# A change to a kernel

A Trainium2 kernel in Tile. Each change is traced through the code before it is run; then its result is given, and at the end why.

## The inputs

From the reference program:

~~~python
kernel_name = 'mk_seq_postln_d1_jaxref_r4_c9e7ab'
_drawn_inputs = setup_inputs
def setup_inputs(seed: int=0):
    np.random.seed(seed)
    _w = jnp.asarray
    def _L0_attn_setup():
        import jax, jax.numpy as jnp
        import numpy as np
        B, T, D_MODEL, D_STATE = (8, 512, 256, 64)
        key = jax.random.key(seed)
        ks = jax.random.split(key, 11)
        def lecun(k, shape):
            fan_in = shape[0]
            return jax.random.normal(k, shape, jnp.float32) / jnp.sqrt(jnp.float32(fan_in))
        return {'x': jax.random.normal(ks[0], (B, T, D_MODEL), jnp.float32), 'W_in': lecun(ks[1], (D_MODEL, D_STATE)), 'b_in': jnp.zeros((D_STATE,), jnp.float32), 'W_gate': lecun(ks[2], (D_MODEL, D_MODEL)), 'b_gate': jnp.zeros((D_MODEL,), jnp.float32), 'A': lecun(ks[3], (D_STATE, D_STATE)), 'Bm': lecun(ks[4], (D_STATE, D_STATE)), 'C': lecun(ks[5], (D_MODEL, D_STATE)), 'D': lecun(ks[6], (D_MODEL, D_STATE)), 'W_out': lecun(ks[7], (D_MODEL, D_MODEL)), 'b_out': jnp.zeros((D_MODEL,), jnp.float32)}
    _L0_attn_in = _L0_attn_setup()
    def _L0_ffn_setup():
        import jax, jax.numpy as jnp
        import numpy as np
        def _binarize(w):
            alpha = jax.lax.stop_gradient(jnp.mean(jnp.abs(w), axis=1, keepdims=True))
            bw = alpha * jnp.sign(w)
            return w + jax.lax.stop_gradient(bw - w)
        key = jax.random.key(seed)
        k1, k2, k3, k4, k5 = jax.random.split(key, 5)
        D, H = (256, 1024)
        x = jax.random.normal(k1, (64, 196, D), dtype=jnp.float32)
        w1 = jax.random.normal(k2, (H, D), dtype=jnp.float32) * 0.02
        b1 = jax.random.normal(k3, (H,), dtype=jnp.float32) * 0.02
        w2 = jax.random.normal(k4, (D, H), dtype=jnp.float32) * 0.02
        b2 = jax.random.normal(k5, (D,), dtype=jnp.float32) * 0.02
        return {'x': x, 'w1': w1, 'b1': b1, 'w2': w2, 'b2': b2}
    _L0_ffn_in = _L0_ffn_setup()
    _d = {'L0_attn_x': _L0_attn_in['x'], 'L0_attn_W_in': _L0_attn_in['W_in'], 'L0_attn_b_in': _L0_attn_in['b_in'], 'L0_attn_W_gate': _L0_attn_in['W_gate'], 'L0_attn_b_gate': _L0_attn_in['b_gate'], 'L0_attn_A': _L0_attn_in['A'], 'L0_attn_Bm': _L0_attn_in['Bm'], 'L0_attn_C': _L0_attn_in['C'], 'L0_attn_D': _L0_attn_in['D'], 'L0_attn_W_out': _L0_attn_in['W_out'], 'L0_attn_b_out': _L0_attn_in['b_out'], 'L0_ffn_w1': _L0_ffn_in['w1'], 'L0_ffn_b1': _L0_ffn_in['b1'], 'L0_ffn_w2': _L0_ffn_in['w2'], 'L0_ffn_b2': _L0_ffn_in['b2']}
    _x0 = _d['L0_attn_x']
    _d['L0_attn_x'] = jax.random.normal(jax.random.fold_in(jax.random.key(seed), 1), (2, 4096, 256), dtype=_x0.dtype)
    del _x0
    return _d
def setup_inputs(seed=0):
    import zlib
    import numpy as np
    out = dict(_drawn_inputs(seed))
    spreads = {'L0_attn_b_in': (0.0, 0.52), 'L0_attn_b_gate': (0.0, 0.727), 'L0_attn_b_out': (0.0, 0.1)}
    factors = {'L0_ffn_b1': 8.0, 'L0_ffn_b2': 2.923}
    for name, (base, spread) in spreads.items():
        noise = np.random.default_rng([zlib.crc32(name.encode()), seed]).standard_normal(out[name].shape)
        drawn = base * np.exp(spread * noise) if base else spread * noise
        out[name] = jnp.asarray(drawn.astype(out[name].dtype))
    for name, factor in factors.items():
        out[name] = (out[name] * factor).astype(out[name].dtype)
    return out
~~~

## The kernel

This version passes the check below.

~~~python
from contextlib import ExitStack
import concourse.bass as bass
import concourse.tile as tile
from concourse import mybir
from concourse._compat import with_exitstack
from concourse.masks import make_identity
FP = mybir.dt.float32
FR = mybir.dt.float32r
I32 = mybir.dt.int32
AF = mybir.ActivationFunctionType
ALU = mybir.AluOpType
AX = mybir.AxisListType
PSUM = bass.MemoryType.PSUM
P = 128
B, T, DM, S, H = 2, 4096, 256, 64, 1024
KD = DM // P
KH = H // P
SEG = 64
L = T // SEG
WARM = 48
N = 512
HN = N // 2
SPC = N // SEG
NC = L // SPC
TB = N // P
EPS = 1e-5
TOL = 2.0**-20
TGB = 10
XTB = 7
OB = 1
ROWS = (slice(0, S), slice(S, P))
@with_exitstack
def gated_recurrence_then_binary_ffn(
    ctx: ExitStack,
    tc: tile.TileContext,
    x: bass.AP,
    xT: bass.AP,
    W_in: bass.AP,
    b_in: bass.AP,
    W_gate: bass.AP,
    b_gate: bass.AP,
    AB: bass.AP,
    CD: bass.AP,
    W_out: bass.AP,
    b_out: bass.AP,
    w1: bass.AP,
    w1T: bass.AP,
    b1: bass.AP,
    w2T: bass.AP,
    b2: bass.AP,
    out: bass.AP,
):
    nc = tc.nc
    cp = ctx.enter_context(tc.tile_pool(name="const", bufs=1))
    xp = ctx.enter_context(tc.tile_pool(name="xin", bufs=2))
    wk = ctx.enter_context(tc.tile_pool(name="work", bufs=2))
    sm = ctx.enter_context(tc.tile_pool(name="small", bufs=4))
    p_s = ctx.enter_context(tc.tile_pool(name="p_s", bufs=1, space=PSUM))
    p_m = ctx.enter_context(tc.tile_pool(name="p_m", bufs=1, space=PSUM))
    p_1 = ctx.enter_context(tc.tile_pool(name="p_1", bufs=3, space=PSUM))
    p_2 = ctx.enter_context(tc.tile_pool(name="p_2", bufs=1, space=PSUM))
    st = [cp.tile([P, L + 1, SEG], FP, name=f"st{b}") for b in range(B)]
    h_of = [st[b][ROWS[b]] for b in range(B)]
    u_of = [st[b][ROWS[1 - b]] for b in range(B)]
    w_in = cp.tile([P, KD, S], FP, name="w_in")
    ab = cp.tile([P, B, S], FP, name="ab")
    cd = cp.tile([P, B, DM], FP, name="cd")
    w_gate = cp.tile([P, KD, DM], FP, name="w_gate")
    w_out = cp.tile([P, KD, DM], FP, name="w_out")
    sg1 = cp.tile([P, KD, H], FR, name="sg1")
    sg2 = cp.tile([P, KH, DM], FR, name="sg2")
    bin_c = cp.tile([P, 1], FP, name="bin_c")
    bg_c = cp.tile([P, KD], FP, name="bg_c")
    b1_c = cp.tile([P, KH], FP, name="b1_c")
    al1 = cp.tile([P, KH], FP, name="al1")
    al2 = wk.tile([P, 2, DM], FP, tag="y", name="al2", bufs=1)
    bo_r = cp.tile([P, DM], FP, name="bo_r")
    b2_r = cp.tile([P, DM], FP, name="b2_r")
    al2_r = cp.tile([P, DM], FP, name="al2_r")
    ident = cp.tile([P, P], FP, name="ident")
    ones = cp.tile([P, P], FP, name="ones")
    neg_half = cp.tile([P, TB], FP, name="neg_half")
    cnt = cp.tile([P, 2], FP, name="cnt")
    flag = cp.tile([1, 1], I32, name="flag")
    x_tiles = {}
    def load_xT(b, c):
        t = xp.tile([P, KD, N], FP, tag="xt", name=f"xt{b}_{c}", bufs=XTB)
        nc.sync.dma_start(out=t, in_=xT[b, c])
        x_tiles[b, c] = t
    u_order = [(i + (L - WARM) // SPC) % NC for i in range(NC)]
    nc.scalar.dma_start(out=w_in, in_=W_in)
    load_xT(0, u_order[0])
    load_xT(1, u_order[0])
    nc.scalar.dma_start(out=bin_c, in_=b_in)
    nc.scalar.dma_start(out=ab, in_=AB)
    nc.scalar.dma_start(out=bg_c, in_=b_gate)
    nc.scalar.dma_start(out=w_gate, in_=W_gate)
    for b in range(B):
        nc.gpsimd.memset(h_of[b][:, L - WARM, :], 0.0)
        nc.gpsimd.memset(h_of[b][:, 0, 0:1], 0.0)
    nc.gpsimd.memset(ones, 1.0)
    nc.gpsimd.memset(neg_half, -0.5)
    make_identity(nc, ident)
    nc.vector.tensor_scalar(bg_c, bg_c, 0.5, None, ALU.mult)
    def u_chunk(c):
        ps = p_1.tile([P, N], FP, tag="h", name=f"ps_u{c}")
        for k in range(KD):
            for i in range(2):
                for b in range(B):
                    nc.tensor.matmul(
                        ps[ROWS[1 - b], bass.ts(i, HN)],
                        w_in[:, k, :],
                        x_tiles[b, c][:, k, bass.ts(i, HN)],
                        start=k == 0 and i == 0,
                        stop=k == KD - 1,
                        skip_group_check=True,
                    )
                if k == KD - 1 and i == 1:
                    for b in range(B):
                        r = ROWS[1 - b]
                        nc.vector.tensor_scalar(
                            u_of[b][:, bass.ts(c, SPC), :].rearrange("p j k -> p (j k)"),
                            ps[r, :],
                            bin_c[r, :],
                            None,
                            ALU.add,
                        )
                yield
    p_h = p_s.tile([P, SEG], FP, name="ps_s")
    def steps(j):
        for b in range(B):
            nc.tensor.matmul(
                p_h[ROWS[b], :], ab[:, b, :], st[b][:, j, :], start=True, stop=True
            )
        for b in range(B):
            nc.scalar.activation(h_of[b][:, j + 1, :], p_h[ROWS[b], :], AF.Tanh)
    def first_states():
        for b in range(B):
            nc.scalar.copy(h_of[b][:, 0, 1:SEG], h_of[b][:, L, 0 : SEG - 1])
    def compare():
        d = cp.tile([P, SEG - 1], FP, name="d")
        for b in range(B):
            r = ROWS[b]
            nc.vector.tensor_sub(d[r, :], h_of[b][:, L, 0 : SEG - 1], h_of[b][:, 0, 1:SEG])
        nc.vector.tensor_mul(d, d, d)
        nc.vector.tensor_scalar(d, d, TOL * TOL, None, ALU.is_le)
        nc.vector.tensor_reduce(cnt[:, 0:1], d, AX.X, ALU.add)
        ps = p_1.tile([P, N], FP, tag="h", name="ps_cnt")
        nc.tensor.matmul(ps[0:1, 0:1], ones[:, 0:1], cnt[:, 0:1], start=True, stop=True)
        nc.vector.tensor_copy(flag, ps[0:1, 0:1])
    def load_weights():
        nc.sync.dma_start(out=cd, in_=CD)
        nc.sync.dma_start(out=w_out, in_=W_out)
        nc.sync.dma_start(out=bo_r, in_=b_out.partition_broadcast(P))
        nc.sync.dma_start(out=b2_r, in_=b2.partition_broadcast(P))
        nc.sync.dma_start(out=b1_c, in_=b1)
        nc.vector.tensor_scalar(w_out, w_out, 0.5, None, ALU.mult)
        nc.vector.tensor_scalar(bo_r, bo_r, 0.5, None, ALU.mult)
    def signs(dst, src, nm):
        for i in range(2):
            neg = wk.tile([P, N], FP, tag="o", name=f"neg{nm}_{i}", bufs=1)
            nc.vector.tensor_scalar(neg, src[:, bass.ts(i, N)], 0.0, None, ALU.is_lt)
            nc.vector.scalar_tensor_tensor(
                dst[:, bass.ts(i, N)], src[:, bass.ts(i, N)], 0.0, neg, ALU.is_gt, ALU.subtract
            )
    def load_w1(i):
        half = slice(i * KH // 2, (i + 1) * KH // 2)
        t = wk.tile([P, KH // 2, DM], FP, tag="h", name=f"w1n{i}")
        nc.sync.dma_start(out=t, in_=w1[:, half, :])
        nc.vector.tensor_reduce(al1[:, half], t, AX.X, ALU.add, apply_absolute_value=True)
        nc.vector.tensor_scalar(al1[:, half], al1[:, half], 1.0 / DM, None, ALU.mult)
        t = wk.tile([P, H], FP, tag="h", name=f"w1t{i}")
        nc.sync.dma_start(out=t, in_=w1T[:, i, :])
        signs(sg1[:, i, :], t, f"a{i}")
    def load_w2(i):
        half = slice(i * KH // 2, (i + 1) * KH // 2)
        t = wk.tile([P, KH // 2, DM], FP, tag="h", name=f"w2t{i}")
        nc.sync.dma_start(out=t, in_=w2T[:, half, :])
        nc.vector.tensor_reduce(
            al2[:, i, :], t.rearrange("p j d -> p d j"), AX.X, ALU.add, apply_absolute_value=True
        )
        signs(
            sg2[:, half, :].rearrange("p j d -> p (j d)"), t.rearrange("p j d -> p (j d)"), f"b{i}"
        )
    def mean_w2():
        ps = p_1.tile([P, N], FP, tag="h", name="ps_al2")
        for i in range(2):
            nc.tensor.matmul(ps[:, :DM], ones, al2[:, i, :], start=i == 0, stop=i == 1)
        nc.vector.tensor_scalar(al2_r, ps[:, :DM], 1.0 / H, None, ALU.mult)
        yield
    def stats(r, name, blocks=range(TB)):
        cut = slice(blocks[0], blocks[-1] + 1)
        bs = sm.tile([P, TB, 6], FP, tag="bs", name=f"bs_{name}")
        mv = sm.tile([P, TB, 2], FP, tag="mv", name=f"mv_{name}")
        rs = sm.tile([P, TB], FP, tag="rs", name=f"rs_{name}")
        for i in blocks:
            nc.vector.bn_stats(bs[:, i, :], r[:, i, :])
        for i in blocks:
            nc.vector.bn_aggr(mv[:, i, :], bs[:, i, :])
        nc.vector.tensor_scalar(rs[:, cut], mv[:, cut, 1], EPS, None, ALU.add)
        nc.gpsimd.tensor_tensor(rs[:, cut], rs[:, cut], neg_half[:, cut], ALU.pow)
        return mv, rs
    class Chunk:
        def __init__(self, b, c, name, at=lambda a, b, c: a[b, c], x_tile=None):
            self.b, self.c, self.nm, self.at, self.xt = b, c, name, at, x_tile
        def load_x(self):
            self.xt = xp.tile([P, KD, N], FP, tag="xt", name=f"xt_{self.nm}", bufs=XTB)
            nc.sync.dma_start(out=self.xt, in_=self.at(xT, self.b, self.c))
        def load(self):
            b, c, nm = self.b, self.c, self.nm
            self.hu = xp.tile([P, N], FP, tag="hu", name=f"hu{nm}", bufs=3)
            for r, src in (
                (ROWS[b], h_of[b][:, bass.ds(c * SPC + 1, SPC), :]),
                (ROWS[1 - b], u_of[b][:, bass.ds(c * SPC, SPC), :]),
            ):
                nc.sync.dma_start(out=self.hu[r, :], in_=src.rearrange("p j k -> p (j k)"))
            self.xn = xp.tile([P, TB, DM], FP, tag="xn", name=f"xn{nm}", bufs=4)
            nc.sync.dma_start(out=self.xn, in_=self.at(x, b, c))
            nc.gpsimd.tensor_tensor(
                self.xn, self.xn, bo_r.unsqueeze(1).to_broadcast([P, TB, DM]), ALU.add
            )
        def gate(self):
            self.t = wk.tile([P, KD, N], FP, tag="tg", name=f"tg{self.nm}", bufs=TGB)
            for m in range(KD):
                ps = p_1.tile([P, N], FP, tag="h", name=f"ps_g{self.nm}_{m}")
                for k in range(KD):
                    for i in range(2):
                        nc.tensor.matmul(
                            ps[:, bass.ts(i, HN)],
                            w_gate[:, k, bass.ts(m, P)],
                            self.xt[:, k, bass.ts(i, HN)],
                            start=k == 0 and i == 0,
                            stop=k == KD - 1,
                            skip_group_check=True,
                        )
                        if k == KD - 1 and i == 1:
                            nc.scalar.activation(
                                self.t[:, m, :], ps, AF.Tanh, bias=bg_c[:, m : m + 1], scale=0.5
                            )
                        yield
        def mix(self):
            nm, xt_ = self.nm, self.xt
            ps = p_m.tile([P, KD, N], FP, tag="m", name=f"ps_y{nm}")
            for m in range(KD):
                nc.tensor.matmul(
                    ps[:, m, :], cd[:, self.b, bass.ts(m, P)], self.hu, start=True, stop=True
                )
                if m < KD - 1:
                    yield
            d = wk.tile([P, KD, N], FP, tag="y", name=f"d{nm}", bufs=1)
            nc.vector.tensor_sub(d, ps, xt_)
            nc.vector.scalar_tensor_tensor(d, self.t, 1.0, d, ALU.add, ALU.mult)
            y = self.y = self.t
            nc.vector.scalar_tensor_tensor(y, xt_, 2.0, d, ALU.mult, ALU.add)
            yield
        def project(self, half):
            nm = self.nm
            if half == 0:
                self.ps_z = p_m.tile([P, TB, DM], FP, tag="m", name=f"ps_z{nm}")
            last = (half + 1) * TB // 2 - 1
            for i in range(half * TB // 2, last + 1):
                for k in range(KD):
                    nc.tensor.matmul(
                        self.ps_z[:, i, :],
                        self.y[:, k, bass.ts(i, P)],
                        w_out[:, k, :],
                        start=k == 0,
                        stop=k == KD - 1,
                    )
                if i < last:
                    yield
            if half == 1:
                x1 = self.x1 = self.xn
                nc.vector.scalar_tensor_tensor(x1, self.xn, 2.0, self.ps_z, ALU.mult, ALU.add)
                self.st1 = stats(x1, f"a{nm}")
            yield
        def norm(self):
            mv, rs = self.st1
            nm = sm.tile([P, TB], FP, tag="nm", name=f"nm_{self.nm}")
            nc.vector.scalar_tensor_tensor(nm, mv[:, :, 0], -1.0, rs, ALU.mult, ALU.mult)
            for i in range(TB):
                r = self.x1[:, i, :]
                nc.scalar.activation(r, r, AF.Identity, bias=nm[:, i : i + 1], scale=rs[:, i : i + 1])
            yield
        def turn(self):
            nm = self.nm
            ps = p_m.tile([P, KD, N], FP, tag="m", name=f"ps_t{nm}")
            for k in range(KD):
                for i in range(TB):
                    nc.tensor.transpose(
                        ps[:, k, bass.ts(i, P)], self.x1[:, i, bass.ts(k, P)], ident
                    )
            self.hi = wk.tile([P, KD, N], FR, tag="xhi", name=f"xhi{nm}")
            self.lo = wk.tile([P, KD, N], FR, tag="xlo", name=f"xlo{nm}")
            nc.scalar.copy(self.hi, ps)
            nc.vector.tensor_sub(self.lo, ps, self.hi.bitcast(FP))
            nc.gpsimd.tensor_tensor(
                self.x1, self.x1, b2_r.unsqueeze(1).to_broadcast([P, TB, DM]), ALU.add
            )
            self.h = {}
            yield
        def up(self, g):
            nm = f"{self.nm}_{g}"
            h = wk.tile([P, 2, N], FP, tag="h", name=f"h{nm}")
            for i in range(2):
                j = 2 * g + i
                ps = p_1.tile([P, N], FP, tag="h", name=f"ps_h{nm}_{i}")
                for n, (k, part) in enumerate((k, p) for k in range(KD) for p in (self.hi, self.lo)):
                    nc.tensor.matmul(
                        ps,
                        sg1[:, k, bass.ts(j, P)],
                        part[:, k, :],
                        start=n == 0,
                        stop=n == 2 * KD - 1,
                    )
                nc.scalar.activation(
                    h[:, i, :],
                    ps,
                    AF.Gelu,
                    bias=b1_c[:, j : j + 1],
                    scale=al1[:, j : j + 1],
                )
                if i == 0:
                    yield
            hi = wk.tile([P, 2, N], FR, tag="hhi", name=f"hhi{nm}", bufs=3)
            lo = wk.tile([P, 2, N], FR, tag="hlo", name=f"hlo{nm}", bufs=3)
            nc.scalar.copy(hi, h)
            nc.vector.tensor_sub(lo, h, hi.bitcast(FP))
            self.h[g] = hi, lo
            yield
        def down_part(self, j, tb):
            for part in self.h[j // 2]:
                nc.tensor.matmul(
                    self.ps_o[:, tb, :],
                    part[:, j % 2, bass.ts(tb, P)],
                    sg2[:, j, :],
                    start=j == 0 and part is self.h[j // 2][0] and tb % 2 == 0,
                    stop=j == KH - 1 and part is self.h[j // 2][1],
                    skip_group_check=True,
                )
        def scale(self, blocks=range(TB)):
            cut = slice(blocks[0], blocks[-1] + 1)
            self.o = wk.tile([P, TB, DM], FP, tag="o", name=f"o{self.nm}_{blocks[0]}", bufs=OB)
            row = al2_r.unsqueeze(1).to_broadcast([P, len(blocks), DM])
            nc.vector.tensor_tensor(self.o[:, cut, :], self.ps_o[:, cut, :], row, ALU.mult)
        def add(self, blocks=range(TB)):
            cut = slice(blocks[0], blocks[-1] + 1)
            nc.vector.tensor_add(self.x1[:, cut, :], self.x1[:, cut, :], self.o[:, cut, :])
            self.st2 = stats(self.x1, f"b{self.nm}_{blocks[0]}", blocks)
            yield
        def store(self, blocks=range(TB)):
            cut = slice(blocks[0], blocks[-1] + 1)
            mv, rs = self.st2
            for i in blocks:
                r = self.x1[:, i, :]
                nc.vector.tensor_scalar(
                    r, r, mv[:, i, 0:1], rs[:, i : i + 1], ALU.subtract, ALU.mult
                )
            nc.sync.dma_start(
                out=self.at(out, self.b, self.c)[:, cut, :], in_=self.x1[:, cut, :]
            )
            yield
        def down(self, g):
            nm = self.nm
            if g == 0:
                self.ps_o = p_2.tile([P, TB, DM], FP, tag="o", name=f"ps_o{nm}")
            for i in range(2):
                for tb in range(TB):
                    self.down_part(2 * g + i, tb)
                if i == 0:
                    yield
            if g == KH // 2 - 1:
                self.scale()
            yield
        def down_end(self):
            for tb in range(TB):
                one = range(tb, tb + 1)
                for j in range(KH // 2, KH):
                    self.down_part(j, tb)
                if tb > 0:
                    yield from self.store(range(tb - 1, tb))
                self.scale(one)
                yield from self.add(one)
            yield from self.store(one)
        def redo(self):
            self.load_x()
            self.load()
            for what, n in (("gate", 0), ("mix", 0), ("project", 2), ("norm", 0), ("turn", 0)):
                for args in [(i,) for i in range(n)] or [()]:
                    for _ in getattr(self, what)(*args):
                        pass
            for g in range(KH // 2):
                for what in (self.up, self.down):
                    for _ in what(g):
                        pass
            for what in (self.add, self.store):
                for _ in what():
                    pass
    ch = [Chunk(b, c, f"{b}_{c}") for c in range(NC) for b in range(B)]
    COST = {"u": 450, "gate": 430, "mix": 860, "project": 860, "turn": 430, "up": 860, "down": 860}
    plan = [("warm", j) for j in range(L - WARM, L)] + [("main", j) for j in range(L)]
    done = 0
    since = 0
    have_u = 0
    def next_steps():
        nonlocal done, since
        kind, j = plan[done]
        if kind == "main" and j == 0:
            first_states()
        steps(j)
        done += 1
        since = 0
    def emit(what, pieces, pace):
        nonlocal since
        for _ in pieces:
            since += COST.get(what, 0)
            if since >= pace and done < min(have_u, len(plan)):
                next_steps()
    def do(i, what, *args, pace=2800):
        if not 0 <= i < len(ch):
            return
        if what == "load":
            need = WARM + (ch[i].c + 1) * SPC
            while done < need:
                next_steps()
            ch[i].load()
        elif what == "load_x":
            ch[i].load_x()
        else:
            emit(what, getattr(ch[i], what)(*args), pace)
    ET = mybir.EngineType
    early = [i for c in u_order for i in (2 * c, 2 * c + 1) if c < NC - 3]
    with tc.manual_schedule(engines={ET.PE, ET.Activation, ET.DVE}):
        gates = iter([piece for i in early for piece in [i] * 8])
        gens = {}
        def gate_pieces(n):
            for _ in range(n):
                i = next(gates, None)
                if i is None:
                    return
                if i not in gens:
                    ch[i].xt = x_tiles[ch[i].b, ch[i].c]
                    gens[i] = ch[i].gate()
                next(gens[i], None)
                yield
        for n, c in enumerate(u_order):
            if n + 1 < NC:
                for b in range(B):
                    load_xT(b, u_order[n + 1])
            if n == 1:
                load_weights()
            if 2 <= n < 6:
                load_w1(n - 2) if n < 4 else load_w2(n - 4)
            emit("u", u_chunk(c), 400)
            have_u += SPC if n < NC - 2 else 0
            if n == NC - 2:
                have_u = WARM + SPC
            if n == NC - 1:
                have_u = len(plan)
            emit("gate", gate_pieces((8, 8, 8, 8, 8, 6, 2, 8)[n]), 400)
        do(0, "load", pace=400)
        do(1, "load", pace=400)
        emit("gate", gate_pieces(4), 400)
        emit("", mean_w2(), 400)
        do(0, "mix", pace=800)
        emit("gate", gate_pieces(6), 400)
        do(0, "project", 0, pace=800)
        do(0, "project", 1, pace=800)
        emit("gate", gate_pieces(4), 400)
        do(1, "mix", pace=800)
        emit("gate", gate_pieces(5), 400)
        do(0, "norm")
        emit("gate", gate_pieces(5), 400)
        do(0, "turn", pace=800)
        do(2, "load", pace=800)
        do(0, "up", 0)
        do(1, "project", 0, pace=800)
        do(1, "project", 1, pace=800)
        for c in range(len(ch)):
            do(c + 4, "load_x")
            if c:
                do(c, "up", 0)
            do(c - 1, "down", 2)
            do(c + 3, "load")
            do(c + 1, "norm")
            do(c + 2, "mix")
            do(c, "up", 1)
            do(c - 1, "down", 3)
            do(c + 1, "turn")
            do(c - 1, "add")
            if c < 6:
                do(c + 10, "load_x")
                do(c + 10, "gate")
            do(c, "up", 2)
            do(c - 1, "store")
            do(c, "down", 0)
            do(c + 2, "project", 0)
            do(c, "up", 3)
            do(c, "down", 1)
            do(c + 2, "project", 1)
        do(len(ch) - 1, "down_end")
        while done < len(plan):
            next_steps()
        compare()
    hs = [cp.tile([P, L + 1], FP, name=f"hs{b}") for b in range(B)]
    met = nc.values_load(flag, min_val=0, max_val=B * S * (SEG - 1))
    with tc.If(met < B * S * (SEG - 1)):
        for b in range(B):
            nc.vector.memset(hs[b][ROWS[b], L : L + 1], 0.0)
        with tc.For_i(0, SEG, 1) as k:
            for b in range(B):
                nc.vector.tensor_copy(hs[b][ROWS[b], 0:1], hs[b][ROWS[b], L : L + 1])
                nc.vector.tensor_copy(
                    hs[b][ROWS[1 - b], 0:L].unsqueeze(2), u_of[b][:, 0:L, bass.ds(k, 1)]
                )
            for j in range(L):
                for b in range(B):
                    nc.tensor.matmul(
                        p_h[ROWS[b], 0:1], ab[:, b, :], hs[b][:, j : j + 1], start=True, stop=True
                    )
                for b in range(B):
                    nc.scalar.activation(hs[b][ROWS[b], j + 1 : j + 2], p_h[ROWS[b], 0:1], AF.Tanh)
            for b in range(B):
                nc.vector.tensor_copy(
                    h_of[b][:, 1 : L + 1, bass.ds(k, 1)], hs[b][ROWS[b], 1 : L + 1].unsqueeze(2)
                )
        for b in range(B):
            with tc.For_i(0, NC, 1) as c:
                again = Chunk(b, c, f"{b}_s", lambda a, b, c: a[b, bass.ds(c, 1)].squeeze(0))
                again.redo()
def kernel(**inputs):
    import numpy as np
    import concourse.bacc as bacc
    from concourse.bass_utils import run_bass_kernel_spmd
    v = {k.removeprefix("L0_"): np.asarray(a) for k, a in inputs.items()}
    rows = lambda a, n: np.ascontiguousarray(a.reshape(n, P, -1).transpose(1, 0, 2))
    both = lambda a, b: np.stack([np.concatenate([a, b], 0), np.concatenate([b, a], 0)], 1)
    xs = v["attn_x"].reshape(B, SEG, L, DM).transpose(0, 2, 1, 3).reshape(B, NC, N, DM)
    arrays = {
        "x": xs.reshape(B, NC, TB, P, DM).transpose(0, 1, 3, 2, 4),
        "xT": xs.reshape(B, NC, N, KD, P).transpose(0, 1, 4, 3, 2),
        "W_in": rows(v["attn_W_in"], KD),
        "b_in": np.concatenate([v["attn_b_in"]] * 2).reshape(P, 1),
        "W_gate": rows(v["attn_W_gate"], KD),
        "b_gate": v["attn_b_gate"].reshape(KD, P).T,
        "AB": both(v["attn_A"], v["attn_Bm"]),
        "CD": both(v["attn_C"].T, v["attn_D"].T),
        "W_out": rows(v["attn_W_out"], KD),
        "b_out": v["attn_b_out"],
        "w1": rows(v["ffn_w1"], KH),
        "w1T": rows(v["ffn_w1"].T, KD),
        "b1": v["ffn_b1"].reshape(KH, P).T,
        "w2T": rows(v["ffn_w2"].T, KH),
        "b2": v["ffn_b2"],
    }
    arrays = {f"in_{k}": np.ascontiguousarray(a) for k, a in arrays.items()}
    nc = bacc.Bacc("TRN2", target_bir_lowering=False, num_devices=1)
    args = [
        nc.dram_tensor(k, a.shape, mybir.dt.from_np(a.dtype), kind="ExternalInput").ap()
        for k, a in arrays.items()
    ]
    args.append(nc.dram_tensor("out_y", (B, NC, P, TB, DM), FP, kind="ExternalOutput").ap())
    with tile.TileContext(nc) as tc:
        gated_recurrence_then_binary_ffn(tc, *args)
    r = run_bass_kernel_spmd(nc, [arrays], core_ids=[0])
    y = r.results[0]["out_y"].transpose(0, 1, 3, 2, 4).reshape(B, L, SEG, DM)
    return np.ascontiguousarray(y.transpose(0, 2, 1, 3).reshape(B, T, DM))
~~~

## The check

Each version is built for the chip and then run in the instruction-level simulator with its race detector on. The run must end, and the outputs must be finite and agree with the reference within bounds. A version can fail by a data race, a semaphore race, a deadlock, NaN or inf, wrong values, a read of memory that it has not written, or a refusal by the build. The simulator fills memory that was never written with NaN and refuses most reads of bytes that still belong to an earlier tile. Tile gives a tile its slot at its first write; tiles of one tag take their slots in the order in which the code first writes them, while other ready work may be reordered; a deadlock over slots is found when the kernel is built. The race detector takes semaphore waits and drains, with what follows from them, as order. Queue order serves between TensorE's matmuls and transposes, except in the row-tile case below; on another engine it does not order a compute instruction's write after an earlier compute instruction's read, whatever the distance. It also counts as data races, when nothing orders them, two engines on one PSUM bank and 32-partition quadrant, reads included; two matmuls from different row tiles of one tiling mode into one bank and quadrant; and two Pool instructions in which different Q7 cores both read or both write the same 16 partitions, the cores being counted from each operand's start partition. A wait on an engine's compute instruction covers its earlier compute instructions. Most reads of SBUF or PSUM bytes last written under another tensor's name are refused, padding included.

## Change 1, to the kernel above

~~~diff
--- before.py
+++ after.py
@@ -84,13 +84,16 @@
     flag = cp.tile([1, 1], I32, name="flag")
     x_tiles = {}
     def load_xT(b, c):
-        t = xp.tile([P, KD, N], FP, tag="xt", name=f"xt{b}_{c}", bufs=XTB)
-        nc.sync.dma_start(out=t, in_=xT[b, c])
-        x_tiles[b, c] = t
+        x_tiles[b, c] = xp.tile([P, KD, N], FP, tag="xt", name=f"xt{b}_{c}", bufs=XTB)
+        nc.sync.dma_start(out=x_tiles[b, c], in_=xT[b, c])
     u_order = [(i + (L - WARM) // SPC) % NC for i in range(NC)]
     nc.scalar.dma_start(out=w_in, in_=W_in)
-    load_xT(0, u_order[0])
-    load_xT(1, u_order[0])
+    for k in range(KD):
+        for b in range(B):
+            c = u_order[0]
+            if k == 0:
+                x_tiles[b, c] = xp.tile([P, KD, N], FP, tag="xt", name=f"xt{b}_{c}", bufs=XTB)
+            nc.sync.dma_start(out=x_tiles[b, c][:, k, :], in_=xT[b, c][:, k, :])
     nc.scalar.dma_start(out=bin_c, in_=b_in)
     nc.scalar.dma_start(out=ab, in_=AB)
     nc.scalar.dma_start(out=bg_c, in_=b_gate)
@@ -154,34 +157,49 @@
         nc.sync.dma_start(out=bo_r, in_=b_out.partition_broadcast(P))
         nc.sync.dma_start(out=b2_r, in_=b2.partition_broadcast(P))
         nc.sync.dma_start(out=b1_c, in_=b1)
+    def halve_weights():
         nc.vector.tensor_scalar(w_out, w_out, 0.5, None, ALU.mult)
         nc.vector.tensor_scalar(bo_r, bo_r, 0.5, None, ALU.mult)
     def signs(dst, src, nm):
         for i in range(2):
-            neg = wk.tile([P, N], FP, tag="o", name=f"neg{nm}_{i}", bufs=1)
+            neg = wk.tile([P, N], FP, tag="xlo", name=f"neg{nm}_{i}")
             nc.vector.tensor_scalar(neg, src[:, bass.ts(i, N)], 0.0, None, ALU.is_lt)
             nc.vector.scalar_tensor_tensor(
                 dst[:, bass.ts(i, N)], src[:, bass.ts(i, N)], 0.0, neg, ALU.is_gt, ALU.subtract
             )
-    def load_w1(i):
-        half = slice(i * KH // 2, (i + 1) * KH // 2)
-        t = wk.tile([P, KH // 2, DM], FP, tag="h", name=f"w1n{i}")
-        nc.sync.dma_start(out=t, in_=w1[:, half, :])
-        nc.vector.tensor_reduce(al1[:, half], t, AX.X, ALU.add, apply_absolute_value=True)
-        nc.vector.tensor_scalar(al1[:, half], al1[:, half], 1.0 / DM, None, ALU.mult)
-        t = wk.tile([P, H], FP, tag="h", name=f"w1t{i}")
-        nc.sync.dma_start(out=t, in_=w1T[:, i, :])
-        signs(sg1[:, i, :], t, f"a{i}")
-    def load_w2(i):
-        half = slice(i * KH // 2, (i + 1) * KH // 2)
-        t = wk.tile([P, KH // 2, DM], FP, tag="h", name=f"w2t{i}")
-        nc.sync.dma_start(out=t, in_=w2T[:, half, :])
-        nc.vector.tensor_reduce(
-            al2[:, i, :], t.rearrange("p j d -> p d j"), AX.X, ALU.add, apply_absolute_value=True
-        )
-        signs(
-            sg2[:, half, :].rearrange("p j d -> p (j d)"), t.rearrange("p j d -> p (j d)"), f"b{i}"
-        )
+    w_tiles = {}
+    def load_w(n):
+        half = bass.ts(n % 2, KH // 2)
+        if n < 2:
+            t = wk.tile([P, H], FP, tag="h", name=f"w1t{n}")
+            nc.sync.dma_start(out=t, in_=w1T[:, n, :])
+            t2 = wk.tile([P, KH // 2, DM], FP, tag="o", name=f"w1n{n}", bufs=OB)
+            nc.sync.dma_start(out=t2, in_=w1[:, half, :])
+            w_tiles[n] = t, t2
+        else:
+            t = wk.tile([P, KH // 2, DM], FP, tag="h", name=f"w2t{n}")
+            nc.sync.dma_start(out=t, in_=w2T[:, half, :])
+            w_tiles[n] = t, None
+    def prepare_w(n):
+        half = bass.ts(n % 2, KH // 2)
+        t, t2 = w_tiles[n]
+        if n < 2:
+            nc.vector.tensor_reduce(al1[:, half], t2, AX.X, ALU.add, apply_absolute_value=True)
+            nc.vector.tensor_scalar(al1[:, half], al1[:, half], 1.0 / DM, None, ALU.mult)
+            signs(sg1[:, n, :], t, f"a{n}")
+        else:
+            nc.vector.tensor_reduce(
+                al2[:, n % 2, :],
+                t.rearrange("p j d -> p d j"),
+                AX.X,
+                ALU.add,
+                apply_absolute_value=True,
+            )
+            signs(
+                sg2[:, half, :].rearrange("p j d -> p (j d)"),
+                t.rearrange("p j d -> p (j d)"),
+                f"b{n}",
+            )
     def mean_w2():
         ps = p_1.tile([P, N], FP, tag="h", name="ps_al2")
         for i in range(2):
@@ -203,6 +221,7 @@
     class Chunk:
         def __init__(self, b, c, name, at=lambda a, b, c: a[b, c], x_tile=None):
             self.b, self.c, self.nm, self.at, self.xt = b, c, name, at, x_tile
+            self.borrow = False
         def load_x(self):
             self.xt = xp.tile([P, KD, N], FP, tag="xt", name=f"xt_{self.nm}", bufs=XTB)
             nc.sync.dma_start(out=self.xt, in_=self.at(xT, self.b, self.c))
@@ -220,7 +239,8 @@
                 self.xn, self.xn, bo_r.unsqueeze(1).to_broadcast([P, TB, DM]), ALU.add
             )
         def gate(self):
-            self.t = wk.tile([P, KD, N], FP, tag="tg", name=f"tg{self.nm}", bufs=TGB)
+            tag, bufs = ("hlo", 3) if self.borrow else ("tg", TGB)
+            self.t = wk.tile([P, KD, N], FP, tag=tag, name=f"tg{self.nm}", bufs=bufs)
             for m in range(KD):
                 ps = p_1.tile([P, N], FP, tag="h", name=f"ps_g{self.nm}_{m}")
                 for k in range(KD):
@@ -323,8 +343,12 @@
                 if i == 0:
                     yield
             hi = wk.tile([P, 2, N], FR, tag="hhi", name=f"hhi{nm}", bufs=3)
-            lo = wk.tile([P, 2, N], FR, tag="hlo", name=f"hlo{nm}", bufs=3)
             nc.scalar.copy(hi, h)
+            self.h[g] = h, hi
+            yield
+        def low(self, g):
+            h, hi = self.h[g]
+            lo = wk.tile([P, 2, N], FR, tag="hlo", name=f"hlo{self.nm}_{g}", bufs=3)
             nc.vector.tensor_sub(lo, h, hi.bitcast(FP))
             self.h[g] = hi, lo
             yield
@@ -348,9 +372,9 @@
             nc.vector.tensor_add(self.x1[:, cut, :], self.x1[:, cut, :], self.o[:, cut, :])
             self.st2 = stats(self.x1, f"b{self.nm}_{blocks[0]}", blocks)
             yield
-        def store(self, blocks=range(TB)):
+        def store(self, blocks=range(TB), of=None):
             cut = slice(blocks[0], blocks[-1] + 1)
-            mv, rs = self.st2
+            mv, rs = of or self.st2
             for i in blocks:
                 r = self.x1[:, i, :]
                 nc.vector.tensor_scalar(
@@ -377,10 +401,11 @@
                 one = range(tb, tb + 1)
                 for j in range(KH // 2, KH):
                     self.down_part(j, tb)
+                self.scale(one)
+                before = self.st2 if tb > 0 else None
+                yield from self.add(one)
                 if tb > 0:
-                    yield from self.store(range(tb - 1, tb))
-                self.scale(one)
-                yield from self.add(one)
+                    yield from self.store(range(tb - 1, tb), before)
             yield from self.store(one)
         def redo(self):
             self.load_x()
@@ -390,7 +415,7 @@
                     for _ in getattr(self, what)(*args):
                         pass
             for g in range(KH // 2):
-                for what in (self.up, self.down):
+                for what in (self.up, self.low, self.down):
                     for _ in what(g):
                         pass
             for what in (self.add, self.store):
@@ -403,20 +428,22 @@
     since = 0
     have_u = 0
     def next_steps():
-        nonlocal done, since
+        nonlocal done
         kind, j = plan[done]
         if kind == "main" and j == 0:
             first_states()
         steps(j)
         done += 1
-        since = 0
     def emit(what, pieces, pace):
         nonlocal since
         for _ in pieces:
             since += COST.get(what, 0)
-            if since >= pace and done < min(have_u, len(plan)):
-                next_steps()
+            if since >= pace:
+                since = min(since - pace, pace // 2)
+                if done < min(have_u, len(plan)):
+                    next_steps()
     def do(i, what, *args, pace=2800):
+        nonlocal since
         if not 0 <= i < len(ch):
             return
         if what == "load":
@@ -429,7 +456,8 @@
         else:
             emit(what, getattr(ch[i], what)(*args), pace)
     ET = mybir.EngineType
-    early = [i for c in u_order for i in (2 * c, 2 * c + 1) if c < NC - 3]
+    early = [2 * c + b for c in (2, 3, 4, 5, 0, 1) for b in range(B)]
+    ch[0].borrow = ch[1].borrow = True
     with tc.manual_schedule(engines={ET.PE, ET.Activation, ET.DVE}):
         gates = iter([piece for i in early for piece in [i] * 8])
         gens = {}
@@ -450,36 +478,41 @@
             if n == 1:
                 load_weights()
             if 2 <= n < 6:
-                load_w1(n - 2) if n < 4 else load_w2(n - 4)
-            emit("u", u_chunk(c), 400)
-            have_u += SPC if n < NC - 2 else 0
-            if n == NC - 2:
-                have_u = WARM + SPC
-            if n == NC - 1:
-                have_u = len(plan)
-            emit("gate", gate_pieces((8, 8, 8, 8, 8, 6, 2, 8)[n]), 400)
-        do(0, "load", pace=400)
-        do(1, "load", pace=400)
-        emit("gate", gate_pieces(4), 400)
+                load_w(n - 2)
+            emit("u", u_chunk(c), 730)
+            if n < NC - 2:
+                have_u += SPC
+            else:
+                have_u = WARM + SPC if n == NC - 2 else len(plan)
+            if n == 2:
+                halve_weights()
+            if 3 <= n < 7:
+                prepare_w(n - 3)
+            emit("gate", gate_pieces((10, 10, 10, 10, 10, 7, 7, 0)[n]), 730)
+        do(0, "load", pace=800)
+        do(1, "load", pace=800)
+        emit("gate", gate_pieces(8), 800)
         emit("", mean_w2(), 400)
         do(0, "mix", pace=800)
-        emit("gate", gate_pieces(6), 400)
+        emit("gate", gate_pieces(8), 800)
         do(0, "project", 0, pace=800)
         do(0, "project", 1, pace=800)
-        emit("gate", gate_pieces(4), 400)
+        emit("gate", gate_pieces(4), 800)
         do(1, "mix", pace=800)
-        emit("gate", gate_pieces(5), 400)
+        emit("gate", gate_pieces(6), 800)
         do(0, "norm")
-        emit("gate", gate_pieces(5), 400)
+        emit("gate", gate_pieces(6), 800)
         do(0, "turn", pace=800)
-        do(2, "load", pace=800)
         do(0, "up", 0)
-        do(1, "project", 0, pace=800)
-        do(1, "project", 1, pace=800)
+        do(1, "project", 0)
+        do(1, "project", 1)
+        do(0, "low", 0)
+        do(2, "load")
         for c in range(len(ch)):
             do(c + 4, "load_x")
             if c:
                 do(c, "up", 0)
+                do(c, "low", 0)
             do(c - 1, "down", 2)
             do(c + 3, "load")
             do(c + 1, "norm")
@@ -487,21 +520,24 @@
             do(c, "up", 1)
             do(c - 1, "down", 3)
             do(c + 1, "turn")
+            do(c, "low", 1)
             do(c - 1, "add")
-            if c < 6:
-                do(c + 10, "load_x")
-                do(c + 10, "gate")
+            if c < 4:
+                do(c + 12, "load_x")
+                do(c + 12, "gate")
             do(c, "up", 2)
+            do(c, "low", 2)
             do(c - 1, "store")
             do(c, "down", 0)
             do(c + 2, "project", 0)
             do(c, "up", 3)
             do(c, "down", 1)
+            do(c, "low", 3)
             do(c + 2, "project", 1)
+            if c == len(ch) - 4:
+                assert done == len(plan)
+                compare()
         do(len(ch) - 1, "down_end")
-        while done < len(plan):
-            next_steps()
-        compare()
     hs = [cp.tile([P, L + 1], FP, name=f"hs{b}") for b in range(B)]
     met = nc.values_load(flag, min_val=0, max_val=B * S * (SEG - 1))
     with tc.If(met < B * S * (SEG - 1)):
~~~

### Trace

1. Hunks in order.
 - `load_xT` writes straight into `x_tiles[b, c]`; the first two xt tiles load as two k-halves each.
 - `load_weights` splits off `halve_weights`; `neg` moves from tag "o" to "xlo".
 - `load_w1`/`load_w2` become `load_w` (DMAs; w1n now in tag "o") and `prepare_w` (DVE).
 - `Chunk.borrow` sends a gate tile to tag "hlo" (3 slots) instead of "tg" (`TGB` slots).
 - `up` loses its lo half to `low`; `store` takes `of`; `down_end` and `redo` follow.
 - `emit` carries `since` over; the paces change.
 - `early` becomes 12 chunks; chunks 0 and 1 borrow.
 - The prologue and main loop are reordered; the late gate becomes `c + 12` for `c < 4`.
 - `compare()` moves to c == 12 behind `assert done == len(plan)`.

2. First loads. Each of the two tiles is [P, 2, 512]; k=0 and k=1 slices are both written before `u_chunk(2)` reads either in full. Coverage is complete.

3. The assertion runs while the kernel is traced, so it comes before any scheduling. `len(plan)` is 48 + 64 = 112. At loop c = 12, `do(c + 3, "load")` loads chunk 15, whose `c` is 7: `need = WARM + (ch[i].c + 1) * SPC` = 48 + 64 = 112, and `while done < need: next_steps()` reaches it. The assertion holds.

4. xt slots, `XTB = 7`. `u_order` is 2,3,4,5,6,7,0,1. Gate pieces per trip are 10,10,10,10,10,7,7,0 = 64, which is chunks 4..11 at 8 pieces each.
 - Trip 0 finishes chunk 4; trip 1 chunk 5; trip 2 chunk 6; trip 3 chunks 7 and 8; trip 4 chunk 9; trip 5 chunk 10; trip 6 chunk 11.
 - Trip 2 loads the 7th and 8th tiles; the 8th takes chunk 4's slot, free since trip 0.
 - Trip 5 loads (0,0) and (1,0), the 13th and 14th; the 14th takes the slot of (0,5), which chunk 10's gate reads until trip 5. The first reader of the 14th is `u_chunk(0)` in trip 6. That gate needs no later load, so the sync DMA merely waits.
 - Trip 6 loads (0,1) and (1,1); the 15th takes the slot of (1,5), read by chunk 11's gate until trip 6, before `u_chunk(1)` in trip 7.
 No cycle arises on xt here.

5. Weight staging. Tag "h" has 2 slots: w1t0 (trip 2), w1t1 (trip 3), w2t2 (trip 4, after `prepare_w(0)` of trip 3). Tag "o" has one: w1n1 in trip 3 waits for the reduce in `prepare_w(0)` of the same trip, whose data came in trip 2. `w_out` and `bo_r` are loaded in trip 1 and halved in trip 2, before `project` or `load` uses them. `neg` needs 2 KiB in a 4 KiB "xlo" slot. Each wait points at work that can run.

6. hlo. Chunks 0 and 1 each take one of three 4 KiB slots; [P, KD, 512] equals lo's [P, 2, 512]. `low(0, 0)` takes the third, and comes after `project` of chunk 1, so by `low(0, 1)` both borrowed slots are released.

7. tg. Question: is a slot free for each late gate? `TGB = 10` stays. The early list is chunks 4,5,6,7,8,9,10,11,0,1,2,3. Chunks 0 and 1 borrow, leaving 4..11 (eight) and 2, 3 (two): ten tiles. The gate pieces after the u loop total 8+8+4+6+6 = 32, so chunks 0..3 are all gated before the main loop, and all ten tg slots are taken.

8. Releases. `mix` sets `y = self.y = self.t`, so a tg tile lives until `project(1)` of its chunk. Before the loop only chunks 0 and 1 are projected, and both sit in hlo. So no tg slot is released before c = 0.

9. Loop c = 0, in order: `up(0,1)`, `turn(1)`, `low(0,1)`, then `if c < 4` gives `ch[12].load_x` and `ch[12].gate`. Chunk 12 does not borrow; it is the eleventh tg tile. Its first write is the ScalarE Tanh into `self.t[:, 0, :]`. The earliest release is chunk 2's, by `do(c + 2, "project", 1)`, the last line of this same iteration. Chunk 4's is two trips later.

10. Question: can TensorE reach that project while ScalarE waits? PE, Activation and DVE are under `tc.manual_schedule`, so their order is as written. After the gate's matmuls on PE:
 - gate m=0 and m=1 take two of the three p_1 "h" banks, both waiting for the blocked Tanh;
 - `up(0, 2)` i=0 takes the third, and its Gelu stands behind the blocked Tanh on ScalarE;
 - `up(0, 2)` i=1 needs a fourth, so its matmul waits for a bank that only ScalarE can release.
 `project` of chunk 2 stands behind that matmul. Both orders are fixed by `tc.manual_schedule`, so neither passes the block.

11. Comparison with the passing code: there chunks 0 and 1 held tg slots and were projected before the loop, so the gate of chunk 10 at c = 0 took chunk 0's slot. Borrowing moved exactly those early releases out of tg, and the list of ten still fills it. The cycle is Tanh(12) → project(2) → p_1 bank → Tanh(12).

12. Remaining places. `store(..., before)` uses the earlier block's statistics from the `sm` pool of 4 slots, with at most two live. `down` at the last use reads `self.h[g]` only after `low`: for g=3, `low(c,3)` precedes `down(c,3)` in the next trip. `compare` at c = 12 follows all 112 steps, and its inputs are final.

13. Weighing: the tg cycle lies on every schedule that keeps the written engine order, and is met when slots are assigned, before any value is computed. Nothing earlier fails in tracing, as step 3 shows. The forecast is a deadlock over slots found by the build; the doubt is only whether the fixed engine order could be relaxed.

Verdict before the run: it deadlocks (chance of passing: 6 in 100).

### Result

The version deadlocked.

~~~text
DeadlockException: Deadlock detected!
Tile xn0_2_1123 (needed by I-1124, InstDMACopy from kernel.py::237) is waiting for a slot of tag 'xn' of pool 'xin' (bufs=4); all of that tag's slots are held by xn0_0_624, xn0_1_893, xn1_0_630, xn1_1_901.
Tile hu0_3_1638 (needed by I-1639, InstDMACopy from kernel.py::235) is waiting for a slot of tag 'hu' of pool 'xin' (bufs=3); all of that tag's slots are held by hu0_2_1120, hu1_1_898, hu1_2_1379.
Tile tg0_6_958 (needed by I-964, InstActivation from kernel.py::257) is waiting for a slot of tag 'tg' of pool 'work' (bufs=10); all of that tag's slots are held by tg0_1_749, tg0_2_141, tg0_3_235, tg0_4_361, tg0_5_460, tg1_1_793, tg1_2_174, tg1_3_293, tg1_4_427, tg1_5_525.
Tile ps_h0_0_2_1_982 (needed by I-983, InstMatmult from kernel.py::329) is waiting for a slot of tag 'h' of pool 'p_1' (bufs=3); all of that tag's slots are held by ps_g0_6_0_959, ps_g0_6_1_965, ps_h0_0_2_0_976.
Tile xt_1_7_1728 (needed by I-1729, InstDMACopy from kernel.py::227) is waiting for a slot of tag 'xt' of pool 'xin' (bufs=7); all of that tag's slots are held by xt1_1_534, xt_0_2_896, xt_0_3_1340, xt_0_7_1469, xt_1_2_1081, xt_1_3_1599, xt_1_6_1210.
If the tiles on a line above must be live at the same time, raise bufs= for their tag or give some of them another tag.
  line 599, in kernel: with tile.TileContext(nc) as tc:
~~~

## Trying a fix

Steps 7 to 10 found it. `tg0_6_958` is chunk 12's gate tile, refused by ten `tg` holders, chunks 2 to 11; I-964 is its Tanh, and `ps_h0_0_2_1_982` the bank blocked behind it. That gate must follow chunk 2's `project(1)`, the first release.

~~~diff
--- before.py
+++ after.py
@@ -525,5 +525,4 @@
             if c < 4:
                 do(c + 12, "load_x")
-                do(c + 12, "gate")
             do(c, "up", 2)
             do(c, "low", 2)
@@ -535,4 +534,6 @@
             do(c, "low", 3)
             do(c + 2, "project", 1)
+            if c < 4:
+                do(c + 12, "gate")
             if c == len(ch) - 4:
                 assert done == len(plan)
~~~

Chunks 2 to 5 now free a `tg` slot just before chunks 12 to 15 each take one, so ten suffice. The `xt` tile of a late gate lives until the iteration's end; with those of chunks c + 2 to c + 4 that makes at most four of seven. The space total is unchanged. `load` still forces all 112 steps before the assertion. The remaining risk is a later fault hidden by this deadlock; the other tags recount cleanly. Chance of passing: 90 in 100.

The patched version passed the check.

The run confirms that the late gates fit once each follows the projection that frees its `tg` slot; the patched version was not run on a chip. The patch cures the fault. It gives up the late gates' place between `add` and `up`, but leaves `load_x`, the borrowing and the ten slots as they were. An eleventh `tg` slot would also break the cycle, but it does not fit: the printed tiles already take about 207 KiB of each partition, the Trainium skill's page "SBUF — State Buffer" gives about 208 KiB as usable, and a slot takes 4 KiB.

## Why change 1 failed

The deciding rule is that a slot is free only after its tile's last access; the code shows where those accesses are, the message names the holders, and the fixed order of ScalarE and TensorE is `tc.manual_schedule`'s. Before the change, the tiles of chunks 0 and 1 were in `tg` and had their last reader before the loop, which kept a slot ready for each late gate.

On a chip. The build stops while the instructions are being ordered, so no program exists and nothing reaches a chip.

The trace in hindsight. The trace's forecast was right, and steps 7 to 10 decided it.

Step 4 is false in part. It says "the 14th takes the slot of (0,5)" and "the 15th takes the slot of (1,5)". Slots come from a free pool, not in rotation: the xt line shows xt1_1 held while the later xt_0_6 is gone. By the end of trip 4 eight tiles are free: those of chunks 4 to 9, and (0,6) and (1,6), which in the prologue only `u_chunk` reads. The 14th needs the seventh release and the 15th the eighth, so neither has to wait for (0,5) or (1,5). The conclusion of no cycle there is unaffected.

The first result settles the doubt about relaxing the engine order: the build found the cycle. The patched version's pass shows that no second fault lay behind it for the check.

To carry over. When tiles of a full tag are moved to another tag under a fixed engine order, recount which holder is released before the next allocation: here the moved tiles were the ones whose early release made room, the early gates of chunks 10 and 11 filled the two slots they left, and the new request came ahead of the first remaining release.
